# A change to a kernel

A Trainium2 kernel in Tile. Each change is traced through the code before it is run; then its result is given, and at the end why.

## The inputs

The reference program's inputs, by name, type and shape:

~~~text
L0_attn_x: float32 [16, 256, 128]
L0_attn_Wqkv: float32 [384, 128]
L0_attn_Wo: float32 [128, 128]
L0_attn_log_xi: float32 [16]
L0_attn_pi_gate_logit: float32 [16]
L0_attn_e_gate_logit: float32 [16]
L0_ffn_wg: float32 [128, 8]
L0_ffn_w_gate: float32 [8, 128, 512]
L0_ffn_w_down: float32 [8, 512, 128]
L1_attn_Wq: float32 [128, 128]
L1_attn_bq: float32 [128]
L1_attn_Wk: float32 [128, 128]
L1_attn_bk: float32 [128]
L1_attn_Wv: float32 [128, 128]
L1_attn_bv: float32 [128]
L1_attn_q_scale: float32 [8]
L1_attn_q_bias: float32 [8]
L1_attn_k_scale: float32 [8]
L1_attn_k_bias: float32 [8]
L1_attn_v_scale: float32 [8]
L1_attn_v_bias: float32 [8]
L1_attn_Wo: float32 [128, 128]
L1_attn_bo: float32 [128]
L1_ffn_W1: float32 [8, 128, 512]
L1_ffn_b1: float32 [8, 512]
L1_ffn_W2: float32 [8, 256, 128]
L1_ffn_b2: float32 [8, 128]
L1_ffn_Wr: float32 [128, 8]
L1_ffn_br: float32 [8]
~~~

## The kernel

This version passes the check below. Parts that the changes do not touch are left out, as marked.

~~~python
from contextlib import ExitStack
import math
import numpy as np
import concourse.bass as bass
import concourse.tile as tile
from concourse import mybir
from concourse._compat import with_exitstack
F32 = mybir.dt.float32
F32R = mybir.dt.float32r
BF = mybir.dt.bfloat16
I32 = mybir.dt.int32
AF = mybir.ActivationFunctionType
ALU = mybir.AluOpType
AX = mybir.AxisListType
PSUM = bass.MemoryType.PSUM
DRAM = bass.MemoryType.DRAM
T = 4096
NT = 32
D = 128
E = 8
CAP = 1024
NB = 16
S = 256
NT0 = 64
PARTS = (16, 16)
NONE = 65536.0
GROUPS = (4, 4, 4, 4, 4, 4, 4, 2, 2)
FETCH = 4
GAPS = (0, 2, 2, 4, 6, 6, 6, 6, 6)
SIZES = (2, 2, 4, 4, 4, 4, 4, 4, 4)
SQ8 = math.sqrt(8.0)
TWO_PI = 2.0 * math.pi
# ... lines 33 to 35 left out
RND = 12582912.0
GT = 8
LA = 14
NV, NQ = 3, 3
EX2 = 228
FR = 84
GS1 = 5
GS = 10
WS = 16
TP = 3
@with_exitstack
def tile_macaron(ctx: ExitStack, tc: tile.TileContext, A, out, phases=("m0", "a0", "m0", "m1", "a1", "m1")):
    nc = tc.nc
    V, G, SC, PE, SY = nc.vector, nc.gpsimd, nc.scalar, nc.tensor, nc.sync
    cp = ctx.enter_context(tc.tile_pool(name="cp", bufs=1))
    dp = ctx.enter_context(tc.tile_pool(name="dp", bufs=1, space=DRAM))
    lp = ctx.enter_context(tc.tile_pool(name="lp", bufs=2))
    def const(name, shape, dt=F32):
        return cp.tile(shape, dt, tag=name, name=name)
    def load(name, shape=None, dt=F32):
        ap = A[name]
        t = const(name, list(shape or ap.shape), dt)
        SY.dma_start(t, ap)
        return t
    X = const("X", [128, NT, D])
    for g in range(4):
        SY.dma_start(X[:, 8 * g : 8 * g + 8, :], A["x"][g * 1024 : (g + 1) * 1024, :].rearrange("(t p) d -> p t d", p=128))
    ident = load("ident")
    iot = load("iota")
    pidx = load("pidx")
    desc = load("desc")
    trib = const("trib", [128, 128], BF)
    idb = const("idb", [128, 128], BF)
    V.tensor_copy(idb, ident)
    rank = load("rank")
    tokid = load("tokid")
    tvf = load("tval")
    tval = const("tvalb", [128, NT], BF)
    V.tensor_copy(tval, tvf)
    tri8 = const("tri8", [128, E, E])
# ... lines 76 to 83 left out
    groups, made = [], []
    oneb = const("oneb", [128, 128], BF)
    G.memset(oneb, 1.0)
    XN = dp.tile([T, D], F32, tag="XN", name="XN")
    def pool(st, name, bufs, space=None, side=None):
        kw = {} if space is None else {"space": space}
        if side:
            kw["side"] = side
        return st.enter_context(tc.tile_pool(name=name, bufs=bufs, reuse_waits="tile", **kw))
    def ln_stats(pl, t0, n, shift, act):
        mv = pl.tile([128, n, 2], F32, tag="ln_mv", name="ln_mv")
        for i in range(n):
            st = pl.tile([128, 6], F32, tag="ln_st", name="ln_st")
            V.bn_stats(st, X[:, t0 + i, :])
            V.bn_aggr(mv[:, i, :], st)
        h = pl.tile([128, n], F32, tag="ln_h", name="ln_h")
        V.tensor_scalar(h, mv[:, :, 1], -0.5, -0.5e-5, ALU.mult, ALU.add)
        y = pl.tile([128, n], F32, tag="ln_r", name="ln_r")
# ... lines 102 to 104 left out
        else:
            ti = pl.tile([128, n], I32, tag="ln_i", name="ln_i")
            v = pl.tile([128, n], F32, tag="ln_v", name="ln_v")
# ... lines 108 to 110 left out
        a = pl.tile([128, n], F32, tag="ln_a", name="ln_a")
        for _ in range(1 if act else 3):
# ... lines 113 to 115 left out
        b = pl.tile([128, n], F32, tag="ln_b", name="ln_b")
# ... lines 117 to 120 left out
    def ln_steps(pl, t0, n, shift):
        mv = pl.tile([128, n, 2], F32, tag=f"ln_mv{n}", name="ln_mv")
        st = pl.tile([128, n, 6], F32, tag=f"ln_st{n}", name="ln_st")
# ... lines 124 to 131 left out
        y = pl.tile([128, n], F32, tag=f"ln_r{n}", name="ln_r")
        SC.activation(y, mv[:, :, 1], AF.Ln, bias=eps5)
        h = pl.tile([128, n], F32, tag=f"ln_h{n}", name="ln_h")
# ... lines 135 to 138 left out
        a = pl.tile([128, n], F32, tag=f"ln_a{n}", name="ln_a")
# ... lines 140 to 145 left out
        b = pl.tile([128, n], F32, tag=f"ln_b{n}", name="ln_b")
# ... lines 147 to 152 left out
    def run(plan):
        n, live = 0, [[k, g] for k, g in plan]
        while live:
            for x in list(live):
                if x[0] > n:
                    continue
                try:
                    x[0] = n + next(x[1])
                except StopIteration:
                    live.remove(x)
            n += 1
    def drain(g):
        while True:
            try:
                next(g)
            except StopIteration as e:
                return e.value
    class Part:
        def __init__(self, k, t0, n, layer):
            self.t0, self.n, self.end = t0, n, t0 + n
            self.cs, self.sent, self.keys, self.rows = None, [], {}, []
            self.ready = self.done = False
            self.nt, self.XS = (NT0, XS0) if layer == 0 else (2 * n + E - 1, XS1[k])
            if layer == 1:
                self.xe = (n + 1) * 128
                self.eid = const(f"eid{k}", [1, self.nt], I32)
                self.row = const(f"row{k}", [1, self.nt], I32)
                self.code = const(f"code{k}", [128, self.nt])
            self.sidx = const(f"sidx{k}", [128, self.nt], I32)
            self.key = f"rows{len(groups)}"
            groups.append(self.key)
        def await_sent(self, ins, k):
            for i in self.sent[:k]:
                tc.add_manual_dep(ins, i.name, mybir.DependencyInfo(mybir.DependencyClass.Sync, mybir.DependencyReason.DATA), reason="rows")
    class Routing:
        def __init__(self, layer, sizes, gaps=None):
            self.layer, self.sends, self.gaps = layer, bool(sizes), gaps
            self.W = W0 if layer == 0 else W1
            self.LG = const("LG", [128, NT, E])
            self.MK = const("MK", [128, 2, NT, E], BF)
            self.WW = const("WW", [128, 2, NT])
            self.MM = const("MM", [128, 2, NT])
            self.LO = const("LO", [128, 2, NT])
            self.SL = const("SL", [128, 2, NT])
            self.CS = [const(f"CS{k}", [128, 2, E], BF)[:, : 2 - layer] for k in range(2)]
            self.turns = 0
            self.gk = const(f"gk{len(made) % 2}", [128, 2, NT])
            made.append(self)
            self.fidx = None if layer == 0 and sizes else const("fidx", [128, 2, NT], I32)
            self.gidx = None if sizes else const("gidx", [128, NT0], I32)
            cut = PARTS if layer == 1 else (NT,)
            self.parts = [Part(k, sum(cut[:k]), cut[k], layer) for k in range(len(cut))]
            if sizes:
                self.depth = {m: 2 if gaps else sizes.count(m) for m in sizes}
                self.ends = {sum(sizes[: k + 1]): sizes[k] for k in range(len(sizes))}
                self.xg = {}
        def part(self, t0):
            return next(P for P in self.parts if P.t0 <= t0 < P.end)
        def r1(self, t0, n, pp, wk, act):
            r, b = yield from ln_steps(wk, t0, n, 1.0 / D if self.layer == 1 else 0.0)
            if self.sends:
                end = min(e for e in self.ends if e > t0)
                m = self.ends[end]
                if t0 == end - m:
                    self.xg[end] = wk.tile([128, m, D + 2], F32, tag=f"xg{m}", name="xg", bufs=self.depth[m])
                    V.tensor_copy(self.xg[end][:, :, D], tokid[:, t0:end])
                xn = self.xg[end][:, t0 - end + m : t0 - end + m + n, :D]
            else:
                xn = wk.tile([128, n, D], F32, tag=f"rxn{n}", name="rxn")
# ... lines 222 to 231 left out
            xT = wk.tile([128, n * 128], F32, tag=f"rxT{n}", name="rxT")
            for k in range(0, n, 4):
                m = min(4, n - k)
                tp = pp.tile([128, m * 128], F32, tag="mx", name="rtp")
# ... lines 236 to 240 left out
            pl = pp.tile([128, n, E], F32, tag="mx", name="rpl")
# ... lines 242 to 246 left out
        def r2(self, t0, n, pp, wk):
# ... lines 248 to 250 left out
            def be(a):
                return a.rearrange("p (t o) -> p t o", o=1).to_broadcast([128, n, E])
            dsc = desc.rearrange("p (o e) -> p o e", o=1).to_broadcast([128, n, E])
            eq = wk.tile([128, n, E], F32, tag=f"eq{n}", name="eq")
# ... lines 255 to 270 left out
            else:
                ms = wk.tile([128, 1, n, E], BF, tag=f"ms{n}", name="ms")
# ... lines 273 to 275 left out
            C = 2 if L0 else 1
            first = self.sends and L0
            new, old = self.CS[self.turns % 2], P.cs
            self.turns += 1
            lc = pp.tile([128, C + first, n, E], F32, tag="mx", name="rlc")
            PE.matmul(lc[:, :C], lhsT=trib, rhs=km, start=True, stop=n == 1 and old is None)
            def over(a):
                return a.rearrange("p c (o e) -> p c o e", o=1).to_broadcast([128, a.shape[1], n, E])
            if old is not None:
                PE.matmul(lc[:, :C], lhsT=oneb, rhs=over(old), start=False, stop=n == 1)
            for i in range(n - 1):
                PE.matmul(lc[:, :C, i + 1 :, :], lhsT=oneb, rhs=km[:, :, i : i + 1, :].to_broadcast([128, C, n - 1 - i, E]),
                          start=False, stop=i == n - 2)
            ct = wk.tile([128, C, E], F32, tag="ct", name="ct")
            lm = wk.tile([128, 2 + first, n, E], F32, tag=f"lm{n}", name="lm")
# ... lines 291 to 307 left out
            if L0:
# ... lines 309 to 313 left out
                ov = wk.tile([128, 2, n], F32, tag=f"ov{n}", name="ov")
                u = self.LO[:, :, t]
                if first:
                    yield 1
                    V.tensor_tensor(lm[:, 2], lc[:, 2], MK[:, 1], ALU.mult)
                    u = wk.tile([128, 2, n], F32, tag=f"u2{n}", name="u2")
# ... lines 320 to 337 left out
            dx = wk.tile([128, 2, n], I32, tag=f"dx{n}", name="dx", bufs=self.depth[n])
            V.tensor_tensor(dx, ov, sl, ALU.add)
            xg = self.xg.pop(t0 + n)
            V.tensor_copy(xg[:, :, D + 1], WW[:, 0])
            yield TP
            yield from self.dispatch(P, xg, dx, t0, n)
            if t0 + n == P.end:
                yield from self.fin1(P, pp, wk)
        def scatter(self, P, idx, src, key, free, after=()):
            ins = G.indirect_dma_start(out=P.XS, out_offset=bass.IndirectOffsetOnAxis(ap=idx, axis=0), in_=src, in_offset=None,
                                       bounds_check=P.XS.shape[0] - 1, oob_is_err=False).ins
            keys = {k: f"{P.key} {k}" for k in (key, *free)}
            for k in free:
                if k in P.keys:
                    tc.declare_no_dep(ins, group=keys[k], reason="no row of one is another's")
            tc.add_to_no_dep_group(keys[key], ins)
            P.keys.setdefault(key, []).append(ins)
            for k in after:
                for i in P.keys[k]:
                    tc.add_manual_dep(ins, i.name, mybir.DependencyInfo(mybir.DependencyClass.Sync, mybir.DependencyReason.DATA), reason="rows")
            P.sent.append(ins)
        def dispatch(self, P, xg, dx, t0, n):
            later = sum(t0 + n < e <= P.end for e in self.ends)
            gap = self.gaps[later] if self.gaps else min(later, 1)
            for c in (1, 0):
                for i in range(n):
                    if self.layer == 1:
                        self.scatter(P, dx[:, c, i : i + 1], xg[:, i, :], "sent", ["sent"])
                    elif c == 1:
                        self.scatter(P, dx[:, c, i : i + 1], xg[:, i, :], f"second{t0}", list(P.keys))
                    else:
                        before = [k for k in P.keys if k not in ("first", f"second{t0}")]
                        self.scatter(P, dx[:, c, i : i + 1], xg[:, i, :], "first", ["first", f"second{t0}"], before)
                    if gap:
                        yield gap
        def slots(self, sl, c, t0, pp, wk):
            k = wk.tile([128, GT], F32, tag="sk", name="sk")
            kb = wk.tile([128, GT], BF, tag="skb", name="skb")
            wb = wk.tile([128, GT], BF, tag="swb", name="swb")
# ... lines 377 to 383 left out
            def be(a, n):
                return a.rearrange("p (o t) -> p o t", o=1).to_broadcast([128, n, GT])
            oh = wk.tile([128, 128, GT], BF, tag="oh", name="oh")
            V.tensor_tensor(oh, self.iotx, be(wb, 128), ALU.is_equal)
            yield 1
            kv = wk.tile([128, 3, NT0, GT], BF, tag="kv", name="kv")
            V.tensor_tensor(kv[:, 2], self.iotx[:, :NT0, :], be(kb, NT0), ALU.is_equal)
            yield 1
            V.tensor_tensor(kv[:, 0], kv[:, 2], be(tval[:, t0 : t0 + GT], NT0), ALU.mult)
            SC.activation(kv[:, 1], kv[:, 2], AF.Copy, scale=pidx)
            yield 1
            for i in range(GT):
                PE.matmul(self.pacc[c], lhsT=oh[:, :, i], rhs=kv[:, 0:2, :, i], start=t0 + i == 0, stop=t0 + i == NT - 1)
        def fin1(self, P, pp, wk):
            tt = pp.tile([128, 2 - self.layer, E], F32, tag="mx", name="rtt")
            PE.matmul(tt, lhsT=oneb, rhs=P.cs, start=True, stop=True)
            yield 1
            def f32(tag, shape, pl=lp):
                return pl.tile(shape, F32, tag="f" + tag, name=tag, bufs=1)
            def tiles8(a):
                return a.rearrange("p (e o) -> p e o", o=1).to_broadcast([128, E, 8])
            if self.layer == 0:
# ... lines 406 to 418 left out
                PI = wk.tile([128, 2, 2, NT0], F32, tag="PI", name="PI", bufs=1)
# ... lines 420 to 430 left out
                V.tensor_scalar(tk, tk, -128.0, 0.0, ALU.add, ALU.max)
                V.tensor_copy(self.gidx, tk)
                return
            nt, xe, t = P.nt, float(P.xe), slice(P.t0, P.end)
            nn = f32("nn", [128, E])
            V.tensor_copy(nn, tt[:, 0, :])
            tx = wk.tile([128, E], I32, tag="tx", name="tx")
# ... lines 438 to 441 left out
            te = f32("te", [128, E])
# ... lines 443 to 497 left out
        def fin2(self):
            P, = self.parts
            self.gates(P)
            n1 = self.n1
            t2 = lp.tile([128, NT, E], F32, tag="ft2", name="t2", bufs=1)
            V.tensor_tensor(t2, self.MK[:, 1], n1.rearrange("p (o e) -> p o e", o=1).to_broadcast([128, NT, E]), ALU.mult)
            u = lp.tile([128, 2, NT], F32, tag="fu", name="u", bufs=1)
# ... lines 505 to 507 left out
            kp = lp.tile([128, 2, NT], F32, tag="fkp", name="kp", bufs=1)
# ... lines 509 to 512 left out
        def gates(self, P):
            t = slice(P.t0, P.end)
            dd = lp.tile([128, P.n], F32, tag=f"dd{P.n}", name="dd", bufs=1)
# ... lines 516 to 525 left out
            V.tensor_scalar(g[:, 1], g[:, 0], -1.0, 0.5, ALU.mult, ALU.add)
        def plan(self, comb, pp, wk, extra=None):
            sizes = list(self.ends.values()) if self.sends else [GT] * (NT // GT)
            starts = [sum(sizes[:k]) for k in range(len(sizes))]
            ys = [comb.load(t0, n, wk, bufs=sizes.count(n)) for t0, n in zip(starts, sizes)] if comb is not None else None
            def group(k, t0, n):
                if comb is not None:
                    yield from comb.steps(t0, n, ys[k])
                yield from self.r1(t0, n, pp, wk, (self.sends, True))
                yield from self.r2(t0, n, pp, wk)
            return [((GS1 if self.sends else GS) * k, group(k, t0, n)) for k, (t0, n) in enumerate(zip(starts, sizes))]
        def alone(self, extra):
            with ExitStack() as st:
                pp = pool(st, "rps", 6, PSUM)
                wk = pool(st, "rwk", 2)
                ap = pool(st, "rpa", 1, PSUM)
                self.pacc = [ap.tile([128, 2, NT0], F32, tag=f"pacc{c}", name=f"pacc{c}") for c in range(2)]
                with tc.manual_schedule():
                    tc.keep_in_program_order(SC.preload_act_table_set("natural_log_exp_and_others"))
                    self.iotx = wk.tile([128, 128, GT], BF, tag="iotx", name="iotx", bufs=1)
                    V.tensor_copy(self.iotx, iot.rearrange("p (k o) -> p k o", o=1).to_broadcast([128, 128, GT]))
                    run(self.plan(None, pp, wk) + [(0, extra(wk))])
                    drain(self.fin1(self.parts[0], pp, wk))
    def send(R, P, idx, src):
        ins = G.indirect_dma_start(out=P.Y, out_offset=bass.IndirectOffsetOnAxis(ap=idx, axis=0), in_=src, in_offset=None,
                                   bounds_check=2 * T - 1, oob_is_err=False).ins
        if P.rows:
            tc.declare_no_dep(ins, group=P.key, reason="the rows of two slots are never the same")
        tc.add_to_no_dep_group(P.key, ins)
        P.rows.append(ins)
    def experts0(R, prep=None):
        W, P = R.W, R.parts[0]
        P.Y = Y[0] if R.sends else EO0
        with ExitStack() as st:
            ps = pool(st, "eps", 1, PSUM)
            wk = pool(st, "ewk", 2)
            def emit_rows(eo, j0, n):
                if not R.sends:
                    SY.dma_start(P.Y[j0 * 128 : (j0 + n) * 128, :].rearrange("(t p) d -> p t d", p=128), eo[:, :n, :])
                    return
                for i in range(n):
                    send(R, P, P.sidx[:, j0 + i : j0 + i + 1], eo[:, i, :])
            def gather(j0, n):
                gx = wk.tile([128, n, D + 2 if R.sends else D], F32, tag="gx", name="gx", bufs=4)
                if R.sends:
                    ld = SY.dma_start(gx, P.XS[j0 * 128 : (j0 + n) * 128, :].rearrange("(t p) d -> p t d", p=128)).ins
                    P.await_sent(ld, len(P.sent))
                    return gx
                for i in range(n):
                    G.indirect_dma_start(out=gx[:, i, :], out_offset=None, in_=XN,
                                         in_offset=bass.IndirectOffsetOnAxis(ap=R.gidx[:, j0 + i : j0 + i + 1], axis=0))
                return gx
            with tc.manual_schedule():
                NQ = NT0 // 4
                sq = [dict() for _ in range(NQ)]
                side = [[0, g] for g in (prep(ps, wk) if prep is not None else ())]
                def fetch(q):
                    sq[q]["gx"] = gather(4 * q, 4)
                def turn(q):
                    gx = sq[q].pop("gx")
                    tp = ps.tile([128, 512], F32, tag="tp", name="tp", bufs=2)
                    for i in range(4):
                        PE.transpose(tp[:, i * 128 : (i + 1) * 128], gx[:, i, :D], ident)
                    if R.sends:
                        V.tensor_tensor(P.sidx[:, 4 * q : 4 * q + 4], gx[:, :, D], R.adj[:, 4 * q : 4 * q + 4], ALU.add)
                    xh = wk.tile([128, 512], F32R, tag="xh", name="xh")
                    SC.activation(xh, tp, AF.Copy)
                    xl = wk.tile([128, 512], F32R, tag="xl", name="xl")
                    V.tensor_tensor(xl, tp, xh.bitcast(F32), ALU.subtract)
                    sq[q]["x"] = xh, xl
                def up(q, f):
                    e, (xh, xl) = q // 2, sq[q]["x"]
                    ph = ps.tile([128, 512], F32, tag="ph", name="ph", bufs=3)
                    wh = W["gh"][:, e, f * 128 : (f + 1) * 128]
                    wl = W["gl"][:, e, f * 128 : (f + 1) * 128]
                    PE.matmul(ph, lhsT=wh, rhs=xh, start=True, stop=False)
                    PE.matmul(ph, lhsT=wl, rhs=xh, start=False, stop=False)
                    PE.matmul(ph, lhsT=wh, rhs=xl, start=False, stop=True)
                    ge = wk.tile([128, 512], F32, tag="ge", name="ge")
                    SC.activation(ge, ph, AF.Gelu)
                    hh = wk.tile([128, 512], F32R, tag="hh", name="hh", bufs=6)
                    V.tensor_copy(hh, ge)
                    hl = wk.tile([128, 512], F32R, tag="hl", name="hl", bufs=6)
                    V.tensor_tensor(hl, ge, hh.bitcast(F32), ALU.subtract)
                    sq[q][f] = hh, hl
                def down(q, f):
                    e, (hh, hl) = q // 2, sq[q].pop(f)
                    if f == 0:
                        sq[q]["po"] = ps.tile([128, 512], F32, tag="po", name="po", bufs=2)
                    po = sq[q]["po"]
                    PE.matmul(po, lhsT=W["dh"][:, e, f, :], rhs=hh, start=f == 0, stop=False)
                    PE.matmul(po, lhsT=W["dl"][:, e, f, :], rhs=hh, start=False, stop=False)
                    PE.matmul(po, lhsT=W["dh"][:, e, f, :], rhs=hl, start=False, stop=f == 3)
                    if f == 3:
                        sq[q]["oT"] = wk.tile([128, 512], F32, tag="oT", name="oT")
                        SC.activation(sq[q]["oT"], sq[q].pop("po"), AF.Copy)
                def tail(q):
                    oT = sq[q].pop("oT")
                    tq = ps.tile([128, 4, D], F32, tag="tq", name="tq")
                    for i in range(4):
                        PE.transpose(tq[:, i, :], oT[:, i * 128 : (i + 1) * 128], ident)
                    eo = wk.tile([128, 4, D], F32, tag="eo", name="eo")
                    SC.activation(eo, tq, AF.Copy)
                    emit_rows(eo, 4 * q, 4)
# ... lines 630 to 656 left out
    def experts1(R, ps, wk, both):
        W = W1
        pairs = [(P, j) for P in R.parts for j in range(0, P.nt, 2)]
        tiles = [(P, j, p, i) for p, (P, j) in enumerate(pairs) for i in range(min(2, P.nt - j))]
# ... lines 661 to 664 left out
        def fetch(p):
            P, j0 = pairs[p]
            n = min(2, P.nt - j0)
            gx = wk.tile([128, 2, D + 2], F32, tag="gx", name="gx", bufs=FETCH)
            for j in range(j0, j0 + n):
                r = SY.value_load(P.row[0:1, j : j + 1], min_val=0, max_val=E * P.xe - 128)
                ld = SY.dma_start(gx[:, j - j0, :], P.XS[bass.ds(r, 128), :]).ins
                P.await_sent(ld, 2 * P.n + 1 + min(j, E - 1))
            st[p]["gx"] = gx, n
        def turn(p):
# ... lines 675 to 678 left out
            tp = ps.tile([128, 256], F32, tag="mx", name="etp")
            for i in range(n):
                PE.transpose(tp[:, i * 128 : (i + 1) * 128], gx[:, i, :D], ident)
            xh = wk.tile([128, 256], F32R, tag="xh", name="xh")
            SC.activation(xh[:, :w], tp[:, :w], AF.Copy)
            xl = wk.tile([128, 256], F32R, tag="xl", name="xl")
            V.tensor_tensor(xl[:, :w], tp[:, :w], xh.bitcast(F32)[:, :w], ALU.subtract)
            st[p]["x"] = xh, xl
            if P.rowed:
                ne = wk.tile([128, 2], F32, tag="ne", name="ne")
                V.tensor_tensor(ne[:, :n], gx[:, :n, D + 1], P.code[:, j0 : j0 + n], ALU.not_equal)
                V.scalar_tensor_tensor(P.sidx[:, j0 : j0 + n], ne[:, :n], float(T), gx[:, :n, D], ALU.mult, ALU.add)
        def up(P, j, p, i):
            xh, xl = st[p]["x"]
            xs = slice(i * 128, (i + 1) * 128)
            r = PE.value_load(P.eid[0:1, j + i : j + i + 1], min_val=0, max_val=E - 1)
            ph = ps.tile([128, 512], F32, tag="mx", name="eph")
            wh, wl = W["w1h"][:, bass.ds(r, 1), :], W["w1l"][:, bass.ds(r, 1), :]
            PE.matmul(ph, lhsT=xh[:, xs], rhs=wh, start=True, stop=False)
            PE.matmul(ph, lhsT=xh[:, xs], rhs=wl, start=False, stop=False)
            PE.matmul(ph, lhsT=xl[:, xs], rhs=wh, start=False, stop=True)
            sa = wk.tile([128, 256], F32, tag="sa", name="sa")
            SC.activation(sa, ph[:, 0:256], AF.Exp, scale=-1.0)
            V.tensor_scalar(sa, sa, 1e19, 1.0, ALU.min, ALU.add)
            return {"ph": ph, "sa": sa, "r": r, "t": (P, j, p, i), "age": 0}
        def gate(x):
            SC.activation(x["sa"], x["sa"], AF.Ln)
            SC.activation(x["sa"], x["sa"], AF.Exp, scale=-1.0)
        def mul(x):
            sa, ph = x["sa"], x.pop("ph")
            ac = x["ac"] = wk.tile([128, 256], F32, tag="ac", name="ac", bufs=3)
            V.tensor_tensor(sa, ph[:, 0:256], sa, ALU.mult)
            V.tensor_tensor(ac, ph[:, 256:512], sa, ALU.mult)
        def bank(p, i, name, n):
            if i == 0 or not st[p]["both"]:
                st[p][name] = ps.tile([128, 2, n], F32, tag="mx", name=name)
            return st[p][name][:, i if st[p]["both"] else 0, :]
        def across(x):
            P, j, p, i = x["t"]
            ac = x.pop("ac")
            ta = bank(p, i, "eta", 256)
            for f in range(2):
                PE.transpose(ta[:, f * 128 : (f + 1) * 128], ac[:, f * 128 : (f + 1) * 128], ident)
            aT = wk.tile([128, 2, 128], F32, tag="aT", name="aT", bufs=3)
            SC.activation(aT.rearrange("p f t -> p (f t)"), ta, AF.Copy)
            x["aT"] = aT
        def down(x):
# ... lines 726 to 731 left out
            if i == 0:
                st[p]["eo"] = wk.tile([128, 2, D], F32, tag="eo", name="eo", bufs=3)
# ... lines 734 to 774 left out
    class Gather:
        def __init__(self, R, P):
            self.P, self.gk, self.fidx = P, R.gk, R.fidx
        def fetch(self, t0, pl):
            y = pl.tile([128, 2, 2, D], F32, tag="rw2", name="rw", bufs=2)
            for i in range(2):
                for c in range(2):
                    G.indirect_dma_start(out=y[:, c, i, :], out_offset=None, in_=self.P.Y, in_offset=bass.IndirectOffsetOnAxis(ap=self.fidx[:, c, t0 + i : t0 + i + 1], axis=0))
            return y
        def add(self, t0, i, c, y, pool):
            V.scalar_tensor_tensor(X[:, t0 + i, :], y[:, c, i, :], self.gk[:, c, t0 + i : t0 + i + 1], X[:, t0 + i, :], ALU.mult, ALU.add)
    class Rows:
        def __init__(self, R, P):
            self.P, self.gk = P, R.gk
        def fetch(self, t0, pl):
            return self.load(t0, 2, pl, "rw", 2)
        def add(self, t0, i, c, y, pool):
            gk = self.gk
            if pool:
                G.tensor_scalar(y[:, c, i, :], y[:, c, i, :], gk[:, c, t0 + i : t0 + i + 1], 0.0, ALU.mult, ALU.add)
                G.tensor_tensor(X[:, t0 + i, :], X[:, t0 + i, :], y[:, c, i, :], ALU.add)
            else:
                V.scalar_tensor_tensor(X[:, t0 + i, :], y[:, c, i, :], gk[:, c, t0 + i : t0 + i + 1], X[:, t0 + i, :], ALU.mult, ALU.add)
        def load(self, t0, n, pl, tag="yl", bufs=None):
            y = pl.tile([128, 2, n, D], F32, tag=f"{tag}{n}", name="yl", bufs=bufs or NT // n)
            for c in range(2):
                ld = SY.dma_start(y[:, c], self.P.Y[c * T + t0 * 128 : c * T + (t0 + n) * 128, :].rearrange("(t p) d -> p t d", p=128)).ins
                for i in self.P.rows:
                    tc.add_manual_dep(ld, i.name, mybir.DependencyInfo(mybir.DependencyClass.Sync, mybir.DependencyReason.DATA), reason="rows")
            return y
        def steps(self, t0, n, y):
            gk = self.gk
            yield 1
            for i in range(n):
                SC.activation(y[:, 1, i, :], y[:, 1, i, :], AF.Copy, scale=gk[:, 1, t0 + i : t0 + i + 1])
                V.scalar_tensor_tensor(X[:, t0 + i, :], y[:, 0, i, :], gk[:, 0, t0 + i : t0 + i + 1], X[:, t0 + i, :], ALU.mult, ALU.add)
                if i % 2:
                    yield 1
                if i % 4 == 3 or i == n - 1:
                    k = i // 4 * 4
                    G.tensor_tensor(X[:, t0 + k : t0 + i + 1, :], X[:, t0 + k : t0 + i + 1, :], y[:, 1, k : i + 1, :], ALU.add)
            yield 2
    Y = [dp.tile([2 * T, D], F32, tag=f"Y{k}", name=f"Y{k}") for k in range(2)]
    XS0 = dp.tile([E * CAP, D + 2], F32, tag="XS0", name="XS0")
    XS1 = [dp.tile([E * (n + 1) * 128, D + 2], F32, tag=f"XS1{k}", name=f"XS1{k}") for k, n in enumerate(PARTS)]
    EO0 = dp.tile([NT0 * 128, D], F32, tag="EO0", name="EO0")
    EO1 = dp.tile([(2 * PARTS[0] + E - 1) * 128, D], F32, tag="EO1", name="EO1")
    W0, W1 = {}, {}
    AT = {}
    def prep_consts():
        trif = lp.tile([128, 128], F32, tag="cm", name="trif", bufs=1)
        SY.dma_start(trif, A["tri"])
        V.tensor_copy(trib, trif)
    def open_w0(w0p):
        for nm in ("gh", "gl"):
            W0[nm] = w0p.tile([128, E, 512], F32R, tag=nm, name=nm)
        for nm in ("dh", "dl"):
            W0[nm] = w0p.tile([128, E, 4, D], F32R, tag=nm, name=nm)
    def split_w0(pl):
        ws = [pl.tile([128, 1024], F32, tag=f"ws{e}", name=f"ws{e}", bufs=1) for e in range(E)]
# ... lines 835 to 845 left out
    def zero_y(pp, sp):
        z = sp.tile([128, 8 * (D + 2)], F32, tag="zero", name="zero", bufs=1)
        G.memset(z, 0.0)
        yield 2
        for k in range(8):
            SY.dma_start(Y[0][k * 1024 : (k + 1) * 1024, :].rearrange("(p t) d -> p (t d)", p=128), z[:, : 8 * D])
            yield 2
            SY.dma_start(XS0[k * 1024 : (k + 1) * 1024, :].rearrange("(p t) d -> p (t d)", p=128), z)
            yield 2
    def prep_w1_small(pp, sp):
        W1["wr"] = const("wr1", [128, E])
        W1["b2"] = const("b2p", [3, E, D], BF)
        G.memset(om, 1.0 / 128.0)
        w = sp.tile([128, E], F32, tag="wrr", name="wrr", bufs=1)
        SY.dma_start(w, A["Wr"])
        bb = sp.tile([128, E], F32, tag="brr", name="brr", bufs=1)
        SY.dma_start(bb, A["br"].to_broadcast([128, E]))
        yield 4
        p = pp.tile([128, E], F32, tag="tp", name="p", bufs=2)
        PE.matmul(p, lhsT=om, rhs=w, start=True, stop=True)
        V.tensor_tensor(w, w, bb, ALU.add)
        yield 2
        V.tensor_tensor(W1["wr"], w, p, ALU.subtract)
        yield from split3(sp, W1["b2"].rearrange("p e d -> p (e d)"), A["b2"], E * D)
    def open_w1(w1p):
        W1["w2"] = w1p.tile([128, E, 2, D], F32, tag="w2", name="w2")
        SY.dma_start(W1["w2"], A["W2"])
        for nm in ("w1h", "w1l"):
            W1[nm] = w1p.tile([128, E, 512], F32R, tag=nm, name=nm)
    def prep_w1(pp, sp):
        for e in range(E):
            w = sp.tile([128, 512], F32, tag="w1w", name="w1w")
            SY.dma_start(w, A["W1"][:, e, :])
            bb = sp.tile([128, 512], F32, tag="w1b", name="w1b")
            SY.dma_start(bb, A["b1"][:, e, :].to_broadcast([128, 512]))
            yield 3
            p = pp.tile([128, 512], F32, tag="tp", name="w1p", bufs=2)
            PE.matmul(p, lhsT=om, rhs=w, start=True, stop=True)
            V.tensor_tensor(w, w, bb, ALU.add)
            yield 1
            V.tensor_tensor(w, w, p, ALU.subtract)
            yield 1
            SC.activation(W1["w1h"][:, e, :], w, AF.Copy)
            yield 1
            V.tensor_tensor(W1["w1l"][:, e, :], w, W1["w1h"][:, e, :].bitcast(F32), ALU.subtract)
            yield 1
    def split3(sp, dst, src, n):
        k = n // 128
        cur = sp.tile([128, k], F32, tag=f"s3c{k}", name="s3c", bufs=1)
        SY.dma_start(cur, src.rearrange("o (p k) -> p (o k)", p=128))
        parts = dp.tile([3, n], BF, tag=f"s3d{n}", name="s3d")
        yield 4
        q = sp.tile([128, 3, k], BF, tag=f"s3q{k}", name="s3q", bufs=1)
        for i in range(3):
            V.tensor_copy(q[:, i, :], cur)
            yield 1
            if i < 2:
                V.tensor_tensor(cur, cur, q[:, i, :], ALU.subtract)
                yield 1
        SY.dma_start(parts.rearrange("i (p k) -> p i k", p=128), q)
        yield 3
        SY.dma_start(dst, parts)
    def prep_attn(kind, pp, sp):
        if "sel" not in AT:
            AT["sel"] = load("xsel")
        AT[f"ED{kind}"] = [dp.tile([2, 128, 4, S], F32R, tag=f"ED{kind}{i}", name=f"ED{kind}{i}") for i in range(2)]
        if "EM" not in AT:
            AT["EM"] = [dp.tile([16, S], F32R, tag=f"EM{i}", name=f"EM{i}") for i in range(2)]
        return prep_a0(pp, sp) if kind == 0 else prep_a1(pp, sp)
    def prep_a0(pp, sp):
        for n in ("wq0", "wqs0", "wk0", "wks0", "wv0", "wo0"):
            AT[n] = load(n)
        cos, sin = const("cos", [128, S]), const("sin", [128, S])
        AT["cos"], AT["sin"] = cos, sin
        def tl(tag, shape, dt=F32):
            return sp.tile(shape, dt, tag=tag, name=tag, bufs=1)
# ... lines 922 to 929 left out
        AT["cmb"] = const("cmb", [128, 256], BF)
# ... lines 931 to 936 left out
        SC.activation(xi, col[:, 0:1], AF.Sigmoid)
        V.tensor_copy(AT["cmb"], cm)
        yield 3
        V.reciprocal(xi, xi)
# ... lines 941 to 992 left out
    def prep_a1(pp, sp):
        for n in ("wq1", "wk1", "wv1", "wo1", "bm", "qs", "qb", "ks", "kb"):
            AT[n] = load(n)
        AT["b3"] = const("b3c", [3, 384], BF)
        AT["bo"] = const("bo3", [3, 128], BF)
        def tl(tag, shape, dt=F32):
            return sp.tile(shape, dt, tag=tag, name=tag, bufs=1)
        b3 = tl("b3", [1, 48, 8])
        SY.dma_start(b3.rearrange("p h d -> p (h d)"), A["bqkv"])
        vsb = tl("vsb", [128, 2])
        SY.dma_start(vsb, A["vsb"])
        bo = tl("bo", [1, 128])
        SY.dma_start(bo, A["bo"])
        se = AT["sel"]
        yield 4
        for k, a0 in enumerate((7, 6)):
            er = tl(f"es{k}", [128, S], F32R)
            V.tensor_copy(er, se[:, a0 : a0 + 1].to_broadcast([128, S]))
            yield 1
            for a in AT["ED1"]:
                SY.dma_start(a[k, :, 3, :].bitcast(F32), er.bitcast(F32))
        for n in ("wq1", "wk1", "wv1"):
            w = AT[n].rearrange("p (h d) -> p h d", d=8)
            m = tl("m", [128, 16])
            V.tensor_reduce(m, w, AX.X, ALU.add)
            yield 1
            V.tensor_scalar(m, m, 0.125, None, ALU.mult)
            yield 1
            V.tensor_tensor(w, w, m.rearrange("p (h o) -> p h o", o=1).to_broadcast([128, 16, 8]), ALU.subtract)
            yield 1
        m = tl("mb", [1, 48])
        V.tensor_reduce(m, b3, AX.X, ALU.add)
        yield 1
        V.tensor_scalar(m, m, 0.125, None, ALU.mult)
        yield 1
        V.tensor_tensor(b3, b3, m.rearrange("p (h o) -> p h o", o=1).to_broadcast([1, 48, 8]), ALU.subtract)
        yield 2
        bd = dp.tile([1, 512], F32, tag="bd", name="bd")
        SY.dma_start(bd[:, :384], b3.rearrange("p h d -> p (h d)"))
        yield from split3(sp, AT["b3"], bd[:, :384], 384)
        p = pp.tile([1, 128], F32, tag="tp", name="pb", bufs=2)
        PE.matmul(p, lhsT=vsb[:, 1:2], rhs=AT["wo1"], start=True, stop=True)
        yield 2
        V.tensor_tensor(bo, bo, p, ALU.add)
        yield 2
        SY.dma_start(bd[:, 384:], bo)
        V.tensor_scalar(AT["wo1"], AT["wo1"], vsb[:, 0:1], None, ALU.mult)
        yield from split3(sp, AT["bo"], bd[:, 384:], 128)
    def values(va):
        return va.rearrange("p i (u c) -> p (i u) c", u=2)[:, :, :256].rearrange("p a (h c) -> p a h c", c=32)
    def attn_state(wk):
        Va = [wk.tile([128, 2, 544], F32, tag=f"Va{i}", name=f"Va{i}") for i in range(NV)]
        QZ = [wk.tile([128, 4, 2, S], F32R, tag=f"QZ{i}", name=f"QZ{i}") for i in range(NQ)]
        for q in QZ:
            G.memset(q.bitcast(F32), 0.0)
        for v in Va:
            V.memset(v, 0.0)
            V.memset(values(v)[:, :, :, 8:9], 1.0)
        return Va, QZ
    def attn(kind, combine, R, ps, pl, state, aside=()):
        causal = kind == 0
        ED, EM = AT[f"ED{kind}"], AT["EM"]
        PW = 384 if causal else 512
        Va, QZ = state
        st = ExitStack()
        wk = pool(st, "awk", 1)
        w2 = pool(st, "aw2", 2)
        bs = [dict() for _ in range(NB)]
        def mx(shape, name):
            return ps.tile(shape, F32, tag="mx", name=name)
        def front(b):
# ... lines 1064 to 1075 left out
            xn = wk.tile([128, 2, D], F32, tag="xn", name="xn")
# ... lines 1077 to 1086 left out
            xT = w2.tile([128, S], F32, tag="xT", name="xT", bufs=3)
# ... lines 1088 to 1092 left out
            q = wk.tile([128, 2, S], F32, tag="q", name="q")
            q1 = wk.tile([128, 2, S], F32, tag="q1", name="q1")
            q2 = wk.tile([128, 2, S], F32, tag="q2", name="q2")
            def qk(p, c, w):
                PE.matmul(p[:, c, :], lhsT=AT[w], rhs=xT, start=True, stop=kind == 0)
                if kind == 1:
                    PE.matmul(p[:, c, :], lhsT=AT["b3"][:, c * 128 : (c + 1) * 128], rhs=oneb[0:3, 0:1].to_broadcast([3, S]), start=False, stop=True)
# ... lines 1100 to 1134 left out
            hl = wk.tile([128, 2, 2, S], F32R, tag="hl", name="hl")
# ... lines 1136 to 1150 left out
            kt = wk.tile([128, 4, S], F32R, tag="kT", name="kT", bufs=3)
# ... lines 1152 to 1156 left out
        def fv(b, xT):
# ... lines 1158 to 1170 left out
            vs = wk.tile([128, 32, 8], F32, tag="vs", name="vs")
            vv = wk.tile([128, 32, 8], F32, tag="vv", name="vv")
# ... lines 1173 to 1177 left out
            vr = w2.tile([128, 32], F32, tag="vr", name="vr")
# ... lines 1179 to 1185 left out
        def pass_a(b, k):
            hg, v = divmod(k, 2)
            B = bs[b]
            QT, KT = B["qT"], B["kT"]
            if k == 0:
                B["MX"] = w2.tile([128, 2, 16], F32, tag="MX", name="MX")
                if causal:
                    B["M3"] = w2.tile([128, 16, 3], F32, tag="M3", name="M3")
            sa = [ps.tile([128, 512], F32, tag="mx", name="sa") for _ in range(2)]
# ... lines 1195 to 1207 left out
            def red(u):
                h = 8 * u + 4 * v + hg
                if causal:
                    V.tensor_reduce(B["M3"][:, h, :], sa[u][:, :384].rearrange("p (b k) -> p b k", k=128), AX.X, ALU.max)
                else:
                    V.tensor_reduce(B["MX"][:, :, h], sa[u].rearrange("p (b k) -> p b k", k=256), AX.X, ALU.max)
            return red
        def maxima(b):
            B = bs[b]
            QT, MX = B["qT"], B.pop("MX")
# ... lines 1218 to 1226 left out
            ng = w2.tile([16, S], F32R, tag="ng", name="ng")
# ... lines 1228 to 1234 left out
        def pass_b(b, k):
            hg, v = divmod(k, 2)
            B = bs[b]
            QT, KT = B["qT"], B["kT"]
            sb = [ps.tile([128, 512], F32, tag="mx", name="sb") for _ in range(2)]
# ... lines 1240 to 1245 left out
            pr = wk.tile([128, 512 + PW], F32, tag="P", name="pr", bufs=5)
            B[hg, v] = pr
            def ex(u):
                SC.activation(pr[:, 512 * u : 512 * u + PW], sb[u][:, :PW], AF.Exp, scale=1.0 / SQ8)
                if causal and u == 1:
                    w = pr.rearrange("p (k c) -> p k c", c=128)[:, 0::2, :]
                    G.affine_select(w, w, pattern=[[0, 4], [1, 128]], compare_op=ALU.is_ge, fill=0.0, base=0, channel_multiplier=-1)
            return ex
        def av(b, hg, kt):
            B, va = bs[b], Va[b % NV]
            g2, u = divmod(hg, 2)
            if hg == 0 and kt == 0:
                B["po"] = pl.tile([128, 2, S], F32, tag="po", name="po")
# ... lines 1259 to 1267 left out
        def evac(b, g2):
            B = bs[b]
            if g2 == 0:
                B["oT"] = wk.tile([128, 2, S], F32, tag="oT", name="oT")
            SC.activation(B["oT"][:, g2, :], B["po"][:, g2], AF.Copy)
        def back(b):
# ... lines 1274 to 1281 left out
            rc = w2.tile([128, 32], F32, tag="rc", name="rc")
            V.reciprocal(rc, pv[:, :, 8])
            on = wk.tile([128, 32, 8], F32, tag="on", name="on")
# ... lines 1285 to 1291 left out
            oN = wk.tile([128, S], F32, tag="oN", name="oN")
# ... lines 1293 to 1310 left out
        def advance(gens):
            for g in list(gens):
                if g[0] > 0:
                    g[0] -= 1
                    continue
                try:
                    g[0] = next(g[1]) - 1
                except StopIteration:
                    gens.remove(g)
# ... lines 1320 to 1361 left out
    def attn_pools(st):
        return pool(st, "aps", 7, PSUM), pool(st, "apl", 1, PSUM)
    def layer1(comb):
        with ExitStack() as st:
            ps, pl = attn_pools(st)
            ew = pool(st, "ewk", 2)
            R = Routing(1, SIZES)
            P, Q = R.parts
# ... lines 1370 to 1396 left out
            def combine(b):
                if 2 * b < P.end:
                    return Gather(R, P)
                assert Q.done
                return Rows(R, Q)
            both[0] = False
            attn(1, combine, R2, ps, pl, state, [(-FR, ex), (EX2, ex2)])
            with tc.manual_schedule():
                op = pool(st, "op", 2)
                tc.keep_in_program_order(SC.preload_act_table_set("natural_log_exp_and_others"))
                def finish(p):
                    ys = [(t0, Rows(R2, p).load(t0, 4, op)) for t0 in range(p.t0, p.end, 4)]
                    for t0, y in ys:
                        yield from Rows(R2, p).steps(t0, 4, y)
                        SY.dma_start(out[t0 * 128 : (t0 + 4) * 128, :].rearrange("(t p) d -> p t d", p=128), X[:, t0 : t0 + 4, :])
                both[0] = True
                live, todo = [ex2], list(R2.parts)
                while live or todo:
                    while todo and todo[0].done:
                        live.append(finish(todo.pop(0)))
                    for g in list(live):
                        if next(g, 0) == 0:
                            live.remove(g)
    om = const("om", [128, 128])
    prep_consts()
    W0["wr"] = load("wg")
    w0st, w1st = ExitStack(), ExitStack()
    w0p = pool(w0st, "w0p", 1, side="right")
    pend, R = None, None
    n0 = sum(p == "m0" for p in phases)
    ready = set()
    def preps(names):
        res = []
        for ph in names:
            if ph in ready or ph == "m0":
                continue
            ready.add(ph)
            res.append(prep_w1_small if ph == "m1" else lambda pp, sp, k=int(ph[1]): prep_attn(k, pp, sp))
        return res
    def now(fns):
        with ExitStack() as st, tc.manual_schedule():
            pp, sp = pool(st, "ppw", 1, PSUM), pool(st, "spw", 2)
            for fn in fns:
                drain(fn(pp, sp))
    for i, ph in enumerate(phases):
        if ph == "m0":
            if R is None:
                R = Routing(0, None)
# ... lines 1445 to 1456 left out
            R = None
        elif ph == "a0":
            R = Routing(0, GROUPS, GAPS)
# ... lines 1460 to 1472 left out
            def finish(t0):
                yield from pend.steps(t0, 4, ys[t0 // 4])
                SY.dma_start(out[t0 * 128 : (t0 + 4) * 128, :].rearrange("(t p) d -> p t d", p=128), X[:, t0 : t0 + 4, :])
# ... lines 1476 to 1479 left out
def prep(inputs):
# ... lines 1481 to 1485 left out
    d["iota"] = np.tile(np.arange(128, dtype=f), (128, 1))
    d["pidx"] = np.arange(128, dtype=f)[:, None]
    d["desc"] = np.tile(8 - np.arange(8, dtype=f), (128, 1))
# ... lines 1489 to 1491 left out
    d["tval"] = np.tile(tv, (128, 1))
# ... lines 1493 to 1520 left out
    d["pos"] = np.tile(pos, (128, 1))
# ... lines 1522 to 1544 left out
_INS = ["x", "ident", "iota", "pidx", "desc", "tri", "rank", "tokid", "tval", "wg", "w_gate", "w_down", "W1", "b1", "W2", "b2", "Wr", "br",
        "wq0", "wqs0", "wk0", "wks0", "wv0", "wo0", "hcol", "thb", "pos", "xsel", "cmask",
        "wq1", "wk1", "wv1", "wo1", "qs", "qb", "ks", "kb", "bqkv", "bo", "vsb", "bm"]
def kernel(**inputs):
# ... lines 1549 to 1552 left out
    arrays, A = {}, {}
    for name in _INS:
        arrays[f"in_{name}_dram"] = d[name]
        A[name] = nc.dram_tensor(f"in_{name}_dram", d[name].shape, mybir.dt.from_np(d[name].dtype), kind="ExternalInput").ap()
    out = nc.dram_tensor("out_0_dram", (T, D), F32, kind="ExternalOutput").ap()
# ... lines 1558 to 1562 left out
~~~

## The check

Each version is built for the chip and then run in the instruction-level simulator with its race detector on. The run must end, and the outputs must be finite and agree with the reference within bounds. A version can fail by a data race, a semaphore race, a deadlock, NaN or inf, wrong values, a read of memory that it has not written, or a refusal by the build. The simulator fills memory that was never written with NaN and refuses most reads of bytes that still belong to an earlier tile. Tile gives a tile its slot at its first write; tiles of one tag take their slots in the order in which the code first writes them, while other ready work may be reordered; a deadlock over slots is found when the kernel is built. The race detector takes semaphore waits and drains, with what follows from them, as order. Queue order serves between TensorE's matmuls and transposes, except in the row-tile case below; on another engine it does not order a compute instruction's write after an earlier compute instruction's read, whatever the distance. It also counts as data races, when nothing orders them, two engines on one PSUM bank and 32-partition quadrant, reads included; two matmuls from different row tiles of one tiling mode into one bank and quadrant; and two Pool instructions in which different Q7 cores both read or both write the same 16 partitions, the cores being counted from each operand's start partition. A wait on an engine's compute instruction covers its earlier compute instructions. Most reads of SBUF or PSUM bytes last written under another tensor's name are refused, padding included.

## Change 1, to the kernel above

~~~diff
--- before.py
+++ after.py
@@ -52,9 +52,11 @@
     lp = ctx.enter_context(tc.tile_pool(name="lp", bufs=2))
     def const(name, shape, dt=F32):
         return cp.tile(shape, dt, tag=name, name=name)
-    def load(name, shape=None, dt=F32):
+    def const0(name, shape, dt=F32):
+        return c0p[0].tile(shape, dt, tag=name, name=name)
+    def load(name, make=const):
         ap = A[name]
-        t = const(name, list(shape or ap.shape), dt)
+        t = make(name, list(ap.shape))
         SY.dma_start(t, ap)
         return t
     X = const("X", [128, NT, D])
@@ -81,7 +83,7 @@
     eps5, eps6 = const("eps5", [128, 1]), const("eps6", [128, 1])
     G.memset(eps5, 1e-5)
     G.memset(eps6, 1e-6)
-    groups, made = [], []
+    groups, made, c0p = [], [], []
     oneb = const("oneb", [128, 128], BF)
     G.memset(oneb, 1.0)
     XN = dp.tile([T, D], F32, tag="XN", name="XN")
@@ -169,9 +171,11 @@
                 return e.value
     class Part:
         def __init__(self, k, t0, n, layer):
-            self.t0, self.n, self.end = t0, n, t0 + n
+            self.k, self.t0, self.n, self.end = k, t0, n, t0 + n
             self.cs, self.sent, self.keys, self.rows = None, [], {}, []
             self.ready = self.done = False
+            self.sums = [const(f"CS{k}{i}", [128, 2, E], BF)[:, : 2 - layer] for i in range(2)]
+            self.turns = 0
             self.nt, self.XS = (NT0, XS0) if layer == 0 else (2 * n + E - 1, XS1[k])
             if layer == 1:
                 self.xe = (n + 1) * 128
@@ -194,12 +198,10 @@
             self.MM = const("MM", [128, 2, NT])
             self.LO = const("LO", [128, 2, NT])
             self.SL = const("SL", [128, 2, NT])
-            self.CS = [const(f"CS{k}", [128, 2, E], BF)[:, : 2 - layer] for k in range(2)]
-            self.turns = 0
             self.gk = const(f"gk{len(made) % 2}", [128, 2, NT])
             made.append(self)
             self.fidx = None if layer == 0 and sizes else const("fidx", [128, 2, NT], I32)
-            self.gidx = None if sizes else const("gidx", [128, NT0], I32)
+            self.gidx = None if sizes else const0("gidx", [128, NT0], I32)
             cut = PARTS if layer == 1 else (NT,)
             self.parts = [Part(k, sum(cut[:k]), cut[k], layer) for k in range(len(cut))]
             if sizes:
@@ -275,8 +277,8 @@
                 km = ms
             C = 2 if L0 else 1
             first = self.sends and L0
-            new, old = self.CS[self.turns % 2], P.cs
-            self.turns += 1
+            new, old = P.sums[P.turns % 2], P.cs
+            P.turns += 1
             lc = pp.tile([128, C + first, n, E], F32, tag="mx", name="rlc")
             PE.matmul(lc[:, :C], lhsT=trib, rhs=km, start=True, stop=n == 1 and old is None)
             def over(a):
@@ -342,7 +344,7 @@
             yield TP
             yield from self.dispatch(P, xg, dx, t0, n)
             if t0 + n == P.end:
-                yield from self.fin1(P, pp, wk)
+                yield from self.fin1(P, pp, wk, 0 if t0 + n == NT else self.gaps and self.gaps[-1])
         def scatter(self, P, idx, src, key, free, after=()):
             ins = G.indirect_dma_start(out=P.XS, out_offset=bass.IndirectOffsetOnAxis(ap=idx, axis=0), in_=src, in_offset=None,
                                        bounds_check=P.XS.shape[0] - 1, oob_is_err=False).ins
@@ -357,7 +359,7 @@
                     tc.add_manual_dep(ins, i.name, mybir.DependencyInfo(mybir.DependencyClass.Sync, mybir.DependencyReason.DATA), reason="rows")
             P.sent.append(ins)
         def dispatch(self, P, xg, dx, t0, n):
-            later = sum(t0 + n < e <= P.end for e in self.ends)
+            later = sum(t0 + n < e for e in self.ends)
             gap = self.gaps[later] if self.gaps else min(later, 1)
             for c in (1, 0):
                 for i in range(n):
@@ -394,12 +396,12 @@
             yield 1
             for i in range(GT):
                 PE.matmul(self.pacc[c], lhsT=oh[:, :, i], rhs=kv[:, 0:2, :, i], start=t0 + i == 0, stop=t0 + i == NT - 1)
-        def fin1(self, P, pp, wk):
+        def fin1(self, P, pp, wk, gap=0):
             tt = pp.tile([128, 2 - self.layer, E], F32, tag="mx", name="rtt")
             PE.matmul(tt, lhsT=oneb, rhs=P.cs, start=True, stop=True)
             yield 1
             def f32(tag, shape, pl=lp):
-                return pl.tile(shape, F32, tag="f" + tag, name=tag, bufs=1)
+                return pl.tile(shape, F32, tag=f"f{tag}{P.k}", name=tag, bufs=1)
             def tiles8(a):
                 return a.rearrange("p (e o) -> p e o", o=1).to_broadcast([128, E, 8])
             if self.layer == 0:
@@ -439,6 +441,8 @@
             V.tensor_scalar(tx, tx, pidx, xe * E, ALU.add, ALU.add)
             for e in range(E):
                 self.scatter(P, tx[:, e : e + 1], xtail, "sent", ["sent"])
+                if gap:
+                    yield gap
             te = f32("te", [128, E])
             V.tensor_scalar(te, nn, 1.0 / 128.0, 63.5 / 128.0, ALU.mult, ALU.add)
             yield 1
@@ -688,15 +692,24 @@
                 ne = wk.tile([128, 2], F32, tag="ne", name="ne")
                 V.tensor_tensor(ne[:, :n], gx[:, :n, D + 1], P.code[:, j0 : j0 + n], ALU.not_equal)
                 V.scalar_tensor_tensor(P.sidx[:, j0 : j0 + n], ne[:, :n], float(T), gx[:, :n, D], ALU.mult, ALU.add)
+        regs = {}
+        def expert(P, j):
+            if (P, j) in regs:
+                return regs.pop((P, j))
+            return PE.value_load(P.eid[0:1, j : j + 1], min_val=0, max_val=E - 1)
         def up(P, j, p, i):
             xh, xl = st[p]["x"]
             xs = slice(i * 128, (i + 1) * 128)
-            r = PE.value_load(P.eid[0:1, j + i : j + i + 1], min_val=0, max_val=E - 1)
+            r = expert(P, j + i)
             ph = ps.tile([128, 512], F32, tag="mx", name="eph")
             wh, wl = W["w1h"][:, bass.ds(r, 1), :], W["w1l"][:, bass.ds(r, 1), :]
             PE.matmul(ph, lhsT=xh[:, xs], rhs=wh, start=True, stop=False)
             PE.matmul(ph, lhsT=xh[:, xs], rhs=wl, start=False, stop=False)
             PE.matmul(ph, lhsT=xl[:, xs], rhs=wh, start=False, stop=True)
+            k = tiles.index((P, j, p, i)) + 1
+            if k < len(tiles) and tiles[k][0].ready:
+                Pn, jn, _, n = tiles[k]
+                regs[Pn, jn + n] = expert(Pn, jn + n)
             sa = wk.tile([128, 256], F32, tag="sa", name="sa")
             SC.activation(sa, ph[:, 0:256], AF.Exp, scale=-1.0)
             V.tensor_scalar(sa, sa, 1e19, 1.0, ALU.min, ALU.add)
@@ -854,7 +867,6 @@
             yield 2
     def prep_w1_small(pp, sp):
         W1["wr"] = const("wr1", [128, E])
-        W1["b2"] = const("b2p", [3, E, D], BF)
         G.memset(om, 1.0 / 128.0)
         w = sp.tile([128, E], F32, tag="wrr", name="wrr", bufs=1)
         SY.dma_start(w, A["Wr"])
@@ -866,13 +878,14 @@
         V.tensor_tensor(w, w, bb, ALU.add)
         yield 2
         V.tensor_tensor(W1["wr"], w, p, ALU.subtract)
-        yield from split3(sp, W1["b2"].rearrange("p e d -> p (e d)"), A["b2"], E * D)
     def open_w1(w1p):
         W1["w2"] = w1p.tile([128, E, 2, D], F32, tag="w2", name="w2")
         SY.dma_start(W1["w2"], A["W2"])
+        W1["b2"] = w1p.tile([3, E, D], BF, tag="b2", name="b2")
         for nm in ("w1h", "w1l"):
             W1[nm] = w1p.tile([128, E, 512], F32R, tag=nm, name=nm)
     def prep_w1(pp, sp):
+        yield from split3(sp, W1["b2"].rearrange("p e d -> p (e d)"), A["b2"], E * D)
         for e in range(E):
             w = sp.tile([128, 512], F32, tag="w1w", name="w1w")
             SY.dma_start(w, A["W1"][:, e, :])
@@ -914,8 +927,8 @@
         return prep_a0(pp, sp) if kind == 0 else prep_a1(pp, sp)
     def prep_a0(pp, sp):
         for n in ("wq0", "wqs0", "wk0", "wks0", "wv0", "wo0"):
-            AT[n] = load(n)
-        cos, sin = const("cos", [128, S]), const("sin", [128, S])
+            AT[n] = load(n, const0)
+        cos, sin = const0("cos", [128, S]), const0("sin", [128, S])
         AT["cos"], AT["sin"] = cos, sin
         def tl(tag, shape, dt=F32):
             return sp.tile(shape, dt, tag=tag, name=tag, bufs=1)
@@ -927,7 +940,7 @@
         SY.dma_start(pos, A["pos"])
         cm = tl("cm", [128, 256])
         SY.dma_start(cm, A["cmask"])
-        AT["cmb"] = const("cmb", [128, 256], BF)
+        AT["cmb"] = const0("cmb", [128, 256], BF)
         yield 4
         sg = tl("sg", [128, 2])
         SC.activation(sg, col[:, 1:3], AF.Sigmoid)
@@ -1421,6 +1434,7 @@
     prep_consts()
     W0["wr"] = load("wg")
     w0st, w1st = ExitStack(), ExitStack()
+    c0p.append(pool(w0st, "c0p", 1, side="right"))
     w0p = pool(w0st, "w0p", 1, side="right")
     pend, R = None, None
     n0 = sum(p == "m0" for p in phases)
~~~

### Trace

1. The diff in order, a line each.
- `load` takes a maker; `const0` allocates in `c0p[0]`.
- `c0p` becomes an empty list beside `groups, made`.
- `Part` gains `k`, `sums` (tags `CS00`, `CS01`, `CS10`, `CS11` in `cp`) and `turns`; `Routing` loses `CS` and `turns`.
- `gidx` moves from `cp` to `c0p`.
- `r2` picks `new` from `P.sums`.
- `fin1` gets a gap argument, yields between the tail scatters, and its `f32` tags carry `P.k`.
- `dispatch` counts `later` over all groups, not only the part's.
- `up` loads the next tile's expert register after its matmuls, kept in `regs`.
- `W1["b2"]` moves to `w1p`, and its `split3` moves from `prep_w1_small` to `prep_w1`.
- The attention-0 constants move to `c0p`, a right-side pool in `w0st` opened before `w0p`.

2. `load`. Do the callers fit the new signature? Those printed pass a name alone, such as `load("ident")`; `prep_a0` passes `const0` second. The shape is `list(ap.shape)` in F32, as the old default gave. Closed.

3. `c0p`. Is it filled before its first use? `c0p.append(pool(w0st, ...))` runs before the phase loop, and the earliest uses are `Routing(0, None)` and the `prep_a0` call, both later. The list itself is made before any class uses it. Tags are `gidx`, six weights, `cos`, `sin`, `cmb`, each allocated once: `ready` stops a second `prep_a0`, and `Routing(0, None)` is made only when `R is None`. In the default phases the second m0 takes the `R` that a0 made, whose `gidx` is None.

4. Lifetime of `c0p`. Can `w0st` close before these tiles are last read? `W0` is needed by the second m0, after a0, while the weights serve only attention kind 0 and `gidx` only the first m0's `gather`. The `w0st.close` line is left out (1445-1479), but a pool that holds `W0` through the second m0 outlives them. The stack unwinds in reverse order, `w0p` then `c0p`. Each tile is written by its own DMA or engine instruction before use, under its own name.

5. The sums. Part 0 of layer 1, first group: `old` is None, `new = P.sums[0]`; the second takes `sums[1]` with `old = sums[0]`; the third takes `sums[0]` with `old = sums[1]`. So the written buffer is never the one read. Part 1 starts from None with its own pair. Before, the two parts alternated over one pair. The slice `[:, : 2 - layer]` gives C = 2 for layer 0 and 1 for layer 1, matching `lc[:, :C]`. The lines that write `new` are left out, but they receive the same name and shape.

6. Reuse of the `CS` tags. Layer 1 has two routings, `R` and `R2`, and `CS00` has one slot. Could R2's first write wait on a later read? The last reader of R's part-0 sums is the `tt` matmul at the start of R's part-0 `fin1`. The printed code gives `R2` to the attention, whose aside already runs R's experts, which need that `fin1`'s results. So the reader precedes the writer in program order. Part 1 needs the same of R's part-1 `fin1`; R's groups use `SIZES` with no gaps, and R2's part 1 begins at tile 16. No cycle appears.

7. `later`. Does it index outside `GAPS`? With nine groups `later` is at most 8 and `GAPS` has nine entries, 0 to 8. Group 0: 8, gap 6. Group 3 (end 16): before 0, gap 0; now 5, gap 6. Group 8: 0, gap 0. For `Routing(1, SIZES)` `gaps` is None and the gap is `min(later, 1)`. R2's own construction is left out; GROUPS sums to 16 after four groups, so it fits PARTS.

8. Depth against the longer gaps. With gap 6 a group of 4 takes 2*4*6 = 48 turns, and `xg4` and `dx4` have depth 2. Would group k+2 write `xg` before group k's scatters are emitted? Layer 0 has one part ending at 32, so its groups already run the gap sequence 6, 6, 6, 6, 6, 4, 2, 2, 0 with the same depth and block count. Layer 1 part 0 now has the same 6, 6, 6, 6. The block pace of kind 1 stands in left-out lines; nothing printed makes it shorter.

9. `fin1` with yields. Argument: at t0+n = 32 it is 0; at 16 it is `gaps[-1]` = 6, or None for R. So R2's part 0 spreads eight scatters over 48 turns. What is held meanwhile? `tx` has one user per part, while `nn` is in `lp` as `fnn0`. `tt` is read into `nn` before the first scatter, so the bank is not held across them. With `P.k` in the tag, part 1's `fin1` has separate `fnn1`, so it cannot wait on part 0's. Colliding tags? All end in 0 or 1, unlike `ft2`, `fu`, `fkp`. fin1's remaining lines are left out.

10. `await_sent`. `fetch` waits on `P.sent[: 2 * P.n + 1 + min(j, E - 1)]`, so for n = 16 up to 40 entries. Could a fetch be emitted while only part of the list exists? The eight tail scatters are emitted before `te`, from which the expert tables follow. `fetch` needs `P.row`, whose writer comes later in `fin1`. Where `ready` is set and tested is left out, and the constant `EX2` stays 228 while part 0 finishes up to about 96 turns later. The new `tiles[k][0].ready` shows that `ready` gates traced use. Open only as to unseen lines.

11. The prefetch. Tile 0: `regs` is empty, so `expert` loads; after the matmuls, tile 1's key (P, 1) is stored; tile 1's `up` pops it. At a part border, (P1, 0) is loaded only if P1 is ready; otherwise its own `up` loads it. On the last tile k equals `len(tiles)`, so nothing loads. The key is `jn + n` in both places. Tile tracks the read of `eid` against its writer, and the load lies after the current matmuls in the PE stream, with one extra live register. A separate closure per `experts1` call keeps R and R2 apart.

12. `b2`. Who writes it before it is read? `split3` in `prep_w1` writes parts to DRAM, then `SY.dma_start(dst, parts)` writes all three rows. The Trainium skill says that two DMAs need the first one's completion awaited; Tile supplies that wait through the `dp` tile `s3d1024`. `prep_w1` reads `W1["b2"]`, which `open_w1` creates beside `w1h`, which the same generator fills, so it exists. `s3c8` and `s3q8` differ from prep_a1's `s3c3` and `s3c1`. `om` is still set in `prep_w1_small`.

13. Space. From `cp` go six weights (512 bytes each if 128 columns), `cos` and `sin` at 1024, `cmb` 512, `gidx` 256 and `b2` 2048; most return at the right, `b2` in `w1p`. The doubled `lp` tags are small where printed (`nn` and `te` 32 bytes); the full sum cannot be formed.

14. Weighing. No printed line leads to a failure. The riskiest new access is R2 part 0's delayed tail and the fetches and register loads that follow it, closed by the scatters preceding the tables in `fin1` and by the `ready` test. What remains is the unseen pacing, where a slot deadlock would be the likely form. The forecast is a pass.

Verdict before the run: it passes the check (chance of passing: 70 in 100).

### Result

The version passed the check.

## Why change 1 passed

A near version deadlocked:

~~~text
DeadlockException: Deadlock detected!
Tile nn_10678 (needed by I-10679, InstTensorCopy from kernel.py::436) is waiting for a slot of tag 'fnn' of pool 'lp' (bufs=1); all of that tag's slots are held by nn_10517.
If the tiles on a line above must be live at the same time, raise bufs= for their tag or give some of them another tag.
  line 1569, in kernel: with tile.TileContext(nc) as tc:
~~~

From that version to this one (the hunks that bear on the fault; 7 others are left out):

~~~diff
--- before.py
+++ after.py
@@ -170,7 +172,9 @@
     class Part:
         def __init__(self, k, t0, n, layer):
-            self.t0, self.n, self.end = t0, n, t0 + n
+            self.k, self.t0, self.n, self.end = k, t0, n, t0 + n
             self.cs, self.sent, self.keys, self.rows = None, [], {}, []
             self.ready = self.done = False
+            self.sums = [const(f"CS{k}{i}", [128, 2, E], BF)[:, : 2 - layer] for i in range(2)]
+            self.turns = 0
             self.nt, self.XS = (NT0, XS0) if layer == 0 else (2 * n + E - 1, XS1[k])
             if layer == 1:
@@ -195,10 +199,8 @@
             self.LO = const("LO", [128, 2, NT])
             self.SL = const("SL", [128, 2, NT])
-            self.CS = [const(f"CS{k}", [128, 2, E], BF)[:, : 2 - layer] for k in range(2)]
-            self.turns = 0
             self.gk = const(f"gk{len(made) % 2}", [128, 2, NT])
             made.append(self)
             self.fidx = None if layer == 0 and sizes else const("fidx", [128, 2, NT], I32)
-            self.gidx = None if sizes else const("gidx", [128, NT0], I32)
+            self.gidx = None if sizes else const0("gidx", [128, NT0], I32)
             cut = PARTS if layer == 1 else (NT,)
             self.parts = [Part(k, sum(cut[:k]), cut[k], layer) for k in range(len(cut))]
@@ -276,6 +278,6 @@
             C = 2 if L0 else 1
             first = self.sends and L0
-            new, old = self.CS[self.turns % 2], P.cs
-            self.turns += 1
+            new, old = P.sums[P.turns % 2], P.cs
+            P.turns += 1
             lc = pp.tile([128, C + first, n, E], F32, tag="mx", name="rlc")
             PE.matmul(lc[:, :C], lhsT=trib, rhs=km, start=True, stop=n == 1 and old is None)
@@ -400,5 +402,5 @@
             yield 1
             def f32(tag, shape, pl=lp):
-                return pl.tile(shape, F32, tag="f" + tag, name=tag, bufs=1)
+                return pl.tile(shape, F32, tag=f"f{tag}{P.k}", name=tag, bufs=1)
             def tiles8(a):
                 return a.rearrange("p (e o) -> p e o", o=1).to_broadcast([128, E, 8])
~~~

The easiest place to break was `fin1` of the two layer-1 parts, because the change lets part 0's run late. `dispatch` now counts `later` over all groups, so part 0's last group no longer has gap 0, and, in a routing whose `gaps` is set, `fin1` may `yield gap` between its eight tail scatters. For `Routing(1, SIZES)` `gaps` is None, so there only the last group's dispatch is spaced; the message does not say which routing it met. `nn` stays live through `fin1`'s older yields too: it is written by `V.tensor_copy(nn, tt[:, 0, :])`, read for `te` after the scatters, and read last for `P.row`, many `yield 1`s later. Part 1's `fin1` may therefore write its own `nn` before part 0's last read is emitted.

The line that keeps it right is `tag=f"f{tag}{P.k}"`, with `self.k` set in `Part`: the parts use `fnn0` and `fnn1`.

The near version kept `"f" + tag` with `bufs=1`. Its message says `nn_10678` waits for the only slot of `fnn`, held by `nn_10517`. The message gives no part numbers; the two are likely part 1's and part 0's. The deciding rule: tiles of one tag are first written in code order, and inside `tc.manual_schedule` each engine keeps its written order, so the only slot of a tag (`bufs=1`) is never freed when its last reader stands behind the waiting write on the same engine.

The kernel before the change also has the single tag. Likely its gap-0 last group and unspaced tail let part 0 finish first.

On a chip. No chip run of this version is shown, and a pass in the simulator leaves that open.

The trace in hindsight. The forecast was right. Step 9 decided it: "so it cannot wait on part 0's" is likely the wait the near version died of, since the message names the tag but no parts. The step gave the tag one sentence and did not show that the two `fin1` runs overlap. Step 14 then named the delayed fetches as the riskiest access, though its "slot deadlock would be the likely form" fits. The result settles the open doubts over pacing in steps 8 and 10 and the space sum in step 13 for this build. Steps 4, 6, 7 and 10 rested partly on left-out lines. Step 5 covers a related risk: a shared pair could be overwritten by part 1 before part 0's delayed `tt` matmul reads `P.cs`; that fault alone was not run.

To carry over. When a change adds yields to a generator that runs once per part, look for tiles with `bufs=1` that are read after the new yields, and check that two overlapping runs do not share their tag.
